# A change to a kernel

A Trainium2 kernel in raw Bass. Each change is traced through the code before it is run; then its result is given, and at the end why.

## The inputs

From the reference program:

~~~python
kernel_name = 'mk_xattn_ffn_d1_seqx_r8_2d0b1d'
~~~

The reference program's inputs, by name, type and shape:

~~~text
x: float32 [64, 64, 256]
ctx_2048: float32 [64, 64, 256]
_lenS2: int32 [64]
L0_xattn_w_q: float32 [256, 256]
L0_xattn_b_q: float32 [256]
L0_xattn_w_k: float32 [256, 256]
L0_xattn_b_k: float32 [256]
L0_xattn_w_v: float32 [256, 256]
L0_xattn_b_v: float32 [256]
L0_xattn_w_k_img: float32 [256, 256]
L0_xattn_b_k_img: float32 [256]
L0_xattn_w_v_img: float32 [256, 256]
L0_xattn_b_v_img: float32 [256]
L0_xattn_w_o: float32 [256, 256]
L0_xattn_b_o: float32 [256]
L0_xattn_g_q: float32 [256]
L0_xattn_g_k: float32 [256]
L0_xattn_g_k_img: float32 [256]
L0_ffn_gate_w: float32 [32, 256]
L0_ffn_Rg: float32 [128, 256]
L0_ffn_Ru: float32 [128, 256]
L0_ffn_Rd: float32 [128, 176]
L0_ffn_Ug: float32 [32, 128, 128]
L0_ffn_Cg: float32 [32, 176, 128]
L0_ffn_Uu: float32 [32, 128, 128]
L0_ffn_Cu: float32 [32, 176, 128]
L0_ffn_Ud: float32 [32, 128, 128]
L0_ffn_Cd: float32 [32, 256, 128]
L0_ffn_s_Rg: float32 [128, 256]
L0_ffn_s_Ug: float32 [128, 128]
L0_ffn_s_Cg: float32 [352, 128]
L0_ffn_s_Ru: float32 [128, 256]
L0_ffn_s_Uu: float32 [128, 128]
L0_ffn_s_Cu: float32 [352, 128]
L0_ffn_s_Rd: float32 [128, 352]
L0_ffn_s_Ud: float32 [128, 128]
L0_ffn_s_Cd: float32 [256, 128]
~~~

## The kernel

This version passes the check below. Parts that the changes do not touch are left out, as marked.

~~~python
from contextlib import ExitStack
import numpy as np
import concourse.bass as bass
from concourse import mybir
F32 = mybir.dt.float32
BF16 = mybir.dt.bfloat16
I32 = mybir.dt.int32
U32 = mybir.dt.uint32
ALU = mybir.AluOpType
ACT = mybir.ActivationFunctionType
AX = mybir.AxisListType
P = 128
BATCH, SEQ, DIM = 64, 64, 256
TOKENS = BATCH * SEQ
TILES = TOKENS // P
# ... lines 16 to 22 stand in the diff
HALF = INNER // 2
SHARED = 2 * INNER
SCH = 3
SLAST = SHARED - 2 * P
SPAD = SCH * P
CAP = TOKENS + P
ETILES = (TOKENS * TOPK + EXPERTS * (P - 1)) // P + 1
DUMP = EXPERTS * CAP
FULL = TOKENS * TOPK // P
SPARE = ETILES - FULL
LN_EPS, RMS_EPS = 1e-5, 1e-6
ROW = DIM + 1
RAW = 2 * (RANK + INNER) + RANK + DIM
def live(i, n):
    return not isinstance(i, int) or 0 <= i < n
def past(i, k):
    return not isinstance(i, int) or i >= k
def landed(i, ring, slot, per=16):
    return (i - slot) * (per // ring) + per
# ... lines 42 to 53 left out
def build(nc, a):
    ctx = ExitStack()
    with ctx:
# ... lines 57 to 68 left out
        ident = sb("ident", [P, P])
# ... lines 70 to 73 left out
        headmask = sb("headmask", [P, GH])
# ... lines 75 to 78 left out
        wkv = sb("wkv", [P, CH, 2 * DIM])
        wo = sb("wo", [P, CH, DIM])
        bq = sb("bq", [P, DIM])
        bk = sb("bk", [P, DIM])
# ... lines 83 to 97 left out
        bank03 = ps("bank03", [P, 4, 512])
        bank4, bank5, bank6, bank7 = (ps(f"bank{k}", [P, 512]) for k in range(4, 8))
        loads_first = [(ident, "ident"), (wq, "wq"), (bq, "bq")]
        loads_next = [(wkv, "wkv"), (bk, "bk"), (gq, "gq"), (gk, "gk"), (headmask, "headmask"), (ones, "ones"),
# ... lines 102 to 108 left out
        def entries(engine, part, first, count, top, why):
            src = part[0:1, first:first + count] if isinstance(first, int) else part[0:1, bass.ds(first, count)]
            return nc.values_load_multi_w_load_instructions(
                src, engines=[engine], min_val=0, max_val=top, skip_runtime_bounds_check_because=why)[1]
        with ExitStack() as cx:
# ... lines 114 to 126 left out
            ctxt = asb("ctxt", [P, 2, CH, P])
# ... lines 128 to 133 left out
            qb = asb("qb", [P, 2, DIM])
            kb = asb("kb", [P, 2, DIM])
# ... lines 136 to 138 left out
            v17 = asb("v17", [P, 2, 2, PAIRS, HD + 1])
            v2 = asb("v2", [P, 2, 2, 2, PAIRS, HD + 1])
            qt = asb("qt", [P, 2, CH, P])
            ktm = asb("ktm", [P, 2, 2 * CH, GH, SEQ])
            smax = asb("smax", [P, 2, GROUPS, CH * GH])
            prob = asb("prob", [P, 2, PAIRS, P])
            probt = asb("probt", [P, 2, PAIRS, P])
            rsum = asb("rsum", [P, 2, PAIRS, 2])
# ... lines 147 to 153 left out
            xn2 = asb("xn2", [P, 2, DIM])
            xn2t = asb("xn2t", [P, 2, CH, P])
            rgu = asb("rgu", [P, 2, TOPK, ROW])
            top8 = asb("top8", [P, 2, 8])
            rgl = asb("rgl", [P, 2, DIM + EXPERTS])
            ntop = asb("ntop", [P, 2, 1])
            top8i = asb("top8i", [P, 2, 8], U32)
            topif = asb("topif", [P, 2, TOPK])
            egate = asb("egate", [P, 2, EXPERTS])
            etop = asb("etop", [P, 2, TOPK])
            zsum = asb("zsum", [P, 2, 2])
            wden = asb("wden", [P, 2, 2])
            chosen = asb("chosen", [P, 2, TOPK, EXPERTS])
            member = asb("member", [P, 2, EXPERTS], BF16)
            free = asb("free", [P, EXPERTS])
            rowof = asb("rowof", [P, 2, EXPERTS])
# ... lines 170 to 178 stand in the diff
            c_ps = bank5[:, 448:448 + EXPERTS]
            o_ps = bank5[:, 0:PAIRS * 2 * (HD + 1)].rearrange("p (g r d) -> p g r d", g=PAIRS, r=2)
            x2t_ps = bank6[:, 0:DIM]
            rgl_ps = bank6[:, 0:DIM + EXPERTS]
            xnt_ps = bank7[:, 0:DIM].rearrange("p (c t) -> p c t", c=CH)
            q_ps = bank7[:, 0:DIM]
            up_ps = bank7[:, 0:2 * INNER]
            down_ps = bank6[:, 0:DIM]
            ld_x, ld_ctx, ld_xres, v2_in, st_x1, st_x2t, sc_out = (
                [asem(f"{n}{k}") for k in range(2)]
                for n in ("ld_x", "ld_ctx", "ld_xres", "v2_in", "st_x1", "st_x2t", "sc_out"))
            ld_raw = [asem(f"ld_raw{k}") for k in range(2)]
            down_psum, down_kept, up_psum, up_kept = (asem(n) for n in ("down_psum", "down_kept", "up_psum", "up_kept"))
            st_fill = asem("st_fill")
            rows_done = asem("rows_done")
            ld_first, ld_next, ld_then, ld_shared = (
# ... lines 195 to 201 left out
            xnt_psum, xnt_done, q_psum, kv_psum = (asem(n) for n in ("xnt_psum", "xnt_done", "q_psum", "kv_psum"))
            qb_done, kb_done, v_done, ssq_done, msq_done, rqk_done, kn_done = (
                asem(n) for n in ("qb_done", "kb_done", "v_done", "ssq_done", "msq_done", "rqk_done", "kn_done"))
            qkt_psum, ktm_done, s_psum, smax_done, ssub_done, prob_done = (
                asem(n) for n in ("qkt_psum", "ktm_done", "s_psum", "smax_done", "ssub_done", "prob_done"))
# ... lines 207 to 220 left out
            ctx_t = a["ctxt"].rearrange("p c (t k) -> t p c k", k=P)
# ... lines 222 to 239 left out
            def at_step(s, n):
                return isinstance(s, int) and s == n
            with nc.Block() as block:
                @block.sync
                def _(sp):
                    def constants(loads, done):
                        for tile, name in loads:
                            src = a[name].broadcast_to([P, DIM]) if name in ("bq", "bk", "bo") else a[name]
                            sp.dma_start(tile[:], src).then_inc(done, 16)
                    def body(s, ph):
                        i, b = s, ph % 2
                        if live(i, TILES):
                            if past(i, 2):
                                sp.wait_ge(xn1_done, i - 1)
                            sp.dma_start(xin[:, b, :], at(x_t, i)).then_inc(ld_x[b], 16)
                        if at_step(s, 0):
                            constants(loads_first, ld_first)
                        if live(i, TILES):
                            if past(i, 2):
                                sp.wait_ge(kv_psum, i - 1)
                            src = ctx_t[i] if isinstance(i, int) else \
                                ctx_t[bass.ds(i, 1), :, :, :].rearrange("t p c k -> (t p) c k")
                            sp.dma_start(ctxt[:, b, :, :], src).then_inc(ld_ctx[b], 16)
                        if at_step(s, 0):
                            constants(loads_next, ld_next)
                        i, b = s - 2, ph % 2
                        if live(i, TILES):
                            if past(i, 2):
# ... lines 268 to 274 left out
                        if live(i, TILES):
                            sp.wait_ge(v_done, i + 1)
                            if past(i, 2):
                                sp.wait_ge(o_psum, i - 1)
                            for n in range(2):
                                for r in range(2):
                                    sp.dma_start(v2[SEQ * r:SEQ * (r + 1), b, n, r, :, :],
                                                 v17[SEQ * n:SEQ * (n + 1), b, r, :, :]).then_inc(v2_in[b], 16)
# ... lines 283 to 288 left out
                        if live(e, EXPERTS):
                            if past(e, 2):
                                sp.wait_ge(up_psum, e - 1)
                            sp.dma_start(raw[:, b, :], at(a["raw"], e)).then_inc(ld_raw[b], 16)
                        if at_step(s, 0):
                            constants(loads_then, ld_then)
                        if at_step(s, TILES):
# ... lines 296 to 313 left out
                def _(pe):
# ... lines 315 to 323 left out
                    def p_turn(s, ph, r):
# ... lines 325 to 327 left out
                        if r == 0:
                            pe.wait_ge(prob_done, i + 1)
                            if past(i, 1):
                                pe.wait_ge(x1_done, i)
                        else:
                            pe.wait_ge(pt0_done, i + 1)
                        for k in range(4):
                            blk = 4 * r + k
                            m = nc.tensor.transpose(pt_ps[:, k, :], prob[:, b, blk, :], ident[:, :])
                        m.then_inc(pt_psum, 1)
                    def p_times_v(s, ph):
                        i, b = s - 3, (ph - 3) % 2
                        if not live(i, TILES):
                            return
                        pe.wait_ge(pt1_done, i + 1)
                        if live(s - 6, TILES):
# ... lines 344 to 351 stand in the diff
                                                     v2[:, b, n, :, pair, :], start=True, stop=True)
                        m.then_inc(o_psum, 1)
                    def x_turn(s, ph):
                        i, b = s - 1, (ph - 1) % 2
                        if not live(i, TILES):
                            return
                        pe.wait_ge(xn1_done, i + 1)
                        if live(s - 2, EXPERTS):
                            pe.wait_ge(up_kept, s - 1)
                        for c in range(CH):
                            m = nc.tensor.transpose(xnt_ps[:, c, :], xn1[:, b, c * P:(c + 1) * P], ident[:, :])
                        m.then_inc(xnt_psum, 1)
                    def q_in(s, ph):
                        i, b = s - 1, (ph - 1) % 2
                        if not live(i, TILES):
                            return
                        pe.wait_ge(xnt_done, i + 1)
                        for c in range(CH):
                            m = nc.tensor.matmul(q_ps, xn1t[:, b, c, :], wq[:, c, :], start=(c == 0), stop=(c == CH - 1))
                        m.then_inc(q_psum, 1)
                    def kv_in(s, ph):
                        i, b = s - 1, (ph - 1) % 2
                        if not live(i, TILES):
# ... lines 375 to 386 stand in the diff
                        if not live(i, TILES):
# ... lines 388 to 405 stand in the diff
                            return
# ... lines 407 to 414 stand in the diff
                    def x2_turn(s, ph):
                        i, b = s - 4, ph % 2
                        if not live(i, TILES):
                            return
                        pe.wait_ge(xn2_done, i + 1)
                        if past(i, 1):
                            pe.wait_ge(rgu_done, i)
                        if live(s - 1, EXPERTS):
                            pe.wait_ge(down_kept, s)
                        for c in range(CH):
                            m = nc.tensor.transpose(x2t_ps[:, c * P:(c + 1) * P], xn2[:, b, c * P:(c + 1) * P], ident[:, :])
                        m.then_inc(x2t_psum, 1)
                    def rgu_in(s, ph):
                        i, b = s - 4, ph % 2
                        if not live(i, TILES):
# ... lines 430 to 434 left out
                    def o_turn(s, ph):
# ... lines 436 to 439 left out
                        for c in range(CH):
                            m = nc.tensor.transpose(pt_ps[:, c, :], on[:, b, c * P:(c + 1) * P], ident[:, :])
# ... lines 442 to 450 left out
                    def down_product(s, ph):
                        e, b = s - 1, (ph - 1) % 2
                        if not live(e, EXPERTS):
                            return
                        if live(s - 5, TILES):
                            pe.wait_ge(rgu_done, s - 4)
                        pe.wait_ge(ld_raw[b], landed(e, 2, b))
                        nc.tensor.matmul(down_ps, raw[:, b, o_ud:o_ud + RANK], raw[:, b, o_cd:o_cd + DIM],
                                         start=True, stop=True).then_inc(down_psum, 1)
                    def up_products(s, ph):
                        e, b = s - 1, (ph - 1) % 2
                        if not live(e, EXPERTS):
                            return
                        if live(s - 1, TILES):
                            pe.wait_ge(qb_done, s)
                        nc.tensor.matmul(up_ps[:, 0:INNER], raw[:, b, o_ug:o_ug + RANK],
                                         raw[:, b, o_cg:o_cg + INNER], start=True, stop=True)
                        nc.tensor.matmul(up_ps[:, INNER:2 * INNER], raw[:, b, o_uu:o_uu + RANK],
                                         raw[:, b, o_cu:o_cu + INNER], start=True, stop=True).then_inc(up_psum, 1)
                    def bias_product():
                        pe.wait_ge(set_up, 2 + CH)
                        pe.wait_ge(ld_then, 16 * len(loads_then))
                        for c in range(CH):
                            m = nc.tensor.matmul(bank4[:, 0:DIM], bv_cols[:, c, :], wo[:, c, :],
                                                 start=(c == 0), stop=(c == CH - 1))
                        m.then_inc(bias_psum, 1)
                    def body(s, ph):
                        if at_step(s, 1):
                            pe.wait_ge(ld_first, 16 * len(loads_first))
                        if at_step(s, 3):
# ... lines 481 to 492 stand in the diff
                        p_times_v(s, ph)
                        rgu_in(s, ph)
                        o_turn(s, ph)
                        up_products(s, ph)
                        rank(s, ph)
                        project(s, ph)
                        if at_step(s, 2):
                            bias_product()
                    run(pe, body)
                    pe.wait_ge(rgu_done, TILES)
                    pe.wait_ge(found_done, 1)
                    for k in range(2):
                        m = nc.tensor.matmul(bank6[0:1, k * P:(k + 1) * P], found[:, k:k + 1],
                                             ident[:, :], start=True, stop=True)
                    m.then_inc(found_psum, 1)
                    pe.wait_ge(ld_shared, 4 * 16)
                    nc.tensor.matmul(bank03[:, 0, 0:SHARED], sraw[:, s_ug:s_ug + RANK], sraw[:, s_cg:s_cg + SHARED],
                                     start=True, stop=True)
                    nc.tensor.matmul(bank03[:, 1, 0:SHARED], sraw[:, s_uu:s_uu + RANK], sraw[:, s_cu:s_cu + SHARED],
                                     start=True, stop=True)
                    nc.tensor.matmul(bank03[:, 2, 0:DIM], sraw[:, s_ud:s_ud + RANK], sraw[:, s_cd:s_cd + DIM],
                                     start=True, stop=True).then_inc(sh_psum, 1)
                @block.scalar
                def _(act):
                    act.wait_ge(preset, 3)
                    def p_keep(s, ph, r, done):
                        i, b = s - 3, (ph - 3) % 2
                        if not live(i, TILES):
                            return
                        act.wait_ge(pt_psum, 2 * i + r + 1)
                        nc.scalar.activation(probt[:, b, 4 * r:4 * r + 4, :], pt_ps, ACT.Copy).then_inc(done, 1)
                    def body(s, ph):
                        if at_step(s, 2):
                            act.wait_ge(set_up, 2 + CH)
                        i, b = s - 1, (ph - 1) % 2
# ... lines 528 to 533 stand in the diff
                        i, b = s - 2, ph % 2
# ... lines 535 to 546 stand in the diff
                        p_keep(s, ph, 1, pt1_done)
                        if live(e, EXPERTS):
                            nc.scalar.activation(col(down_w, e), down_ps, ACT.Copy).then_inc(down_kept, 1)
                        i, b = s - 4, ph % 2
                        if live(i, TILES):
                            act.wait_ge(x2t_psum, i + 1)
                            if past(i, 2):
                                act.wait_ge(st_x2t[b], landed(i, 2, b) - 16)
                            nc.scalar.activation(xn2t[:, b, :, :].rearrange("p c t -> p (c t)"), x2t_ps,
                                                 ACT.Copy).then_inc(x2t_done, 1)
                        i, b = s - 1, (ph - 1) % 2
                        if live(i, TILES):
                            act.wait_ge(qb_done, i + 1)
                            if past(i, 1):
                                act.wait_ge(ssq_done, 2 * i)
                            nc.scalar.activation(squares[:, :], qb[:, b, :], ACT.Square,
                                                 accum_out=ssq[:, b, 0:1]).then_inc(ssq_done, 1)
                            act.wait_ge(kb_done, i + 1)
# ... lines 565 to 576 stand in the diff
                            nc.scalar.activation(egate[:, b, :], rgl[:, b, DIM:DIM + EXPERTS], ACT.Exp, bias=ntop[:, b, :],
                                                 accum_out=zsum[:, b, 0:1]).then_inc(gexp_done, 1)
                            nc.scalar.activation(etop[:, b, :], top8[:, b, 0:TOPK], ACT.Exp, bias=ntop[:, b, :],
                                                 accum_out=zsum[:, b, 1:2]).then_inc(gexp_done, 1)
                            act.wait_ge(rgu_done, i + 1)
                            if past(i, 2):
                                act.wait_ge(sc_out[b], landed(i, 2, b, 64) - 64)
                            nc.scalar.activation(rgu[:, b, :, 0:DIM],
                                                 rgl[:, b, 0:DIM].unsqueeze(1).broadcast_to([P, TOPK, DIM]), ACT.Copy)
                            nc.scalar.activation(rgu[:, b, :, DIM:ROW].rearrange("p k o -> p (k o)"), col(names, i),
                                                 ACT.Copy).then_inc(rows_done, 1)
                        i, b = s - 3, (ph - 3) % 2
                        if live(i, TILES):
                            act.wait_ge(ot_psum, i + 1)
                            nc.scalar.activation(ot[:, b, :, :], pt_ps[:, 0:CH, :], ACT.Copy).then_inc(ot_done, 1)
                        e = s - 1
# ... lines 593 to 595 left out
                        if live(i, TILES):
                            act.wait_ge(rgu_psum, i + 1)
                            if past(i, 2):
                                act.wait_ge(topi_done, i - 1)
                            nc.scalar.activation(rgl[:, b, :], rgl_ps, ACT.Copy).then_inc(rgu_done, 1)
                        if live(e, EXPERTS):
                            nc.scalar.activation(col(up_w, e), up_ps, ACT.Copy).then_inc(up_kept, 1)
                        i, b = s - 2, ph % 2
                        if live(i, TILES):
                            act.wait_ge(ssub_done, i + 1)
                            pb = prob[:, b, :, :].rearrange("p q k -> p (q k)")
# ... lines 607 to 609 left out
                def _(pool):
# ... lines 611 to 618 left out
                    def body(s, ph):
# ... lines 620 to 635 left out
                        if live(i, TILES):
                            if past(i, 2):
                                pool.wait_ge(x1_done, i - 1)
                            if at_step(s, 3):
                                pool.wait_ge(bo_done, 1)
                            pool.wait_ge(ld_xres[b], landed(i, 2, b))
                            nc.gpsimd.tensor_tensor(xrb[:, b, :], xres[:, b, :], bo[:, :], ALU.add).then_inc(xrb_done, 1)
# ... lines 643 to 652 left out
                def _(dve):
                    nc.vector.memset(mhalf[:, :], -0.5).then_inc(preset, 1)
                    nc.vector.memset(v17[:, :, :, :, :], 1.0).then_inc(preset, 1)
                    nc.vector.memset(v2[:, :, :, :, :, :], 0.0).then_inc(preset, 1)
                    def rank_keep(s, ph):
# ... lines 658 to 662 left out
                        nc.vector.tensor_tensor(rowof[:, b, :], r_ps, free[:, :], ALU.add).then_inc(rowof_done, 1)
                        nc.vector.tensor_tensor(free[:, :], c_ps, free[:, :], ALU.add).then_inc(free_done, 1)
                    def slot_rows(s, ph):
# ... lines 666 to 669 left out
                        nc.vector.tensor_tensor(picked[:, b, :, :], chosen[:, b, :, :],
                                                rowof[:, b, :].unsqueeze(1).broadcast_to([P, TOPK, EXPERTS]),
                                                ALU.mult).then_inc(picked_done, 1)
                        dve.wait_ge(picked_done, i + 1)
                        nc.vector.tensor_reduce(slotf[:, b, :], picked[:, b, :, :], AX.X, ALU.add).then_inc(slotf_done, 1)
                        dve.wait_ge(slotf_done, i + 1)
                        if past(i, 2):
                            dve.wait_ge(sc_out[b], landed(i, 2, b, 64) - 64)
                        nc.vector.tensor_copy(sloti[:, b, :], slotf[:, b, :]).then_inc(sloti_done, 1)
                    def norm1_stats(s, ph):
# ... lines 680 to 682 left out
                        dve.wait_ge(ld_x[b], landed(i, 2, b))
                        nc.vector.bn_stats(stats[:, b, :], xin[:, b, :]).then_inc(ln1_st, 1)
                    def norm1_mean(s, ph):
# ... lines 686 to 688 left out
                        q_bias(s, ph)
                        if not live(i, TILES):
                            return
                        nc.vector.bn_aggr(mean1[:, b, :], stats[:, b, :]).then_inc(ln1_mv, 1)
                        dve.wait_ge(ln1_mv, i + 1)
                        nc.vector.tensor_scalar(mean1[:, b, 1:2], mean1[:, b, 1:2], LN_EPS, None, ALU.add)\
                            .then_inc(ln1_ve, 1)
                    def norm1(s, ph):
                        i, b = s, ph % 2
                        if not live(i, TILES):
                            return
                        dve.wait_ge(ln1_rstd, i + 1)
                        nc.vector.tensor_scalar(xn1[:, b, :], xin[:, b, :], mean1[:, b, 0:1], rstd1[:, b, :],
                                                ALU.subtract, ALU.mult).then_inc(xn1_done, 1)
                    def soft_max(s, ph):
                        i, b = s - 2, ph % 2
# ... lines 705 to 723 stand in the diff
                            return
# ... lines 725 to 737 stand in the diff
                            return
                        dve.wait_ge(o_psum, i + 1)
                        nc.vector.reciprocal(rsum[:, b, :, :], o_ps[:, :, :, HD]).then_inc(rsum_done, 1)
                        dve.wait_ge(rsum_done, i + 1)
                        ov = on[:, b, :].rearrange("p (g r d) -> p (g r) d", g=PAIRS, r=2)
                        nc.vector.tensor_tensor(
                            ov, o_ps[:, :, :, 0:HD].rearrange("p g r d -> p (g r) d"),
                            rsum[:, b, :, :].rearrange("p g r -> p (g r)").unsqueeze(2).broadcast_to([P, HEADS, HD]),
                            ALU.mult).then_inc(on_done, 1)
                    def mean_square(s, ph):
                        i, b = s - 1, (ph - 1) % 2
                        if not live(i, TILES):
                            return
                        dve.wait_ge(ssq_done, 2 * i + 2)
                        nc.vector.tensor_scalar(ssq[:, b, :], ssq[:, b, :], 1.0 / DIM, RMS_EPS, ALU.mult, ALU.add)\
                            .then_inc(msq_done, 1)
                    def k_norm(s, ph):
# ... lines 755 to 758 left out
                        nc.vector.tensor_scalar(kb[:, b, :], kb[:, b, :], rqk[:, b, 1:2], None, ALU.mult)\
# ... lines 760 to 771 left out
                    def choose(s, ph):
# ... lines 773 to 781 left out
                        if live(i, TILES):
                            dve.wait_ge(topif_done, i + 1)
                            nc.vector.tensor_tensor(chosen[:, b, :, :],
                                                    eiota[:, :].unsqueeze(1).broadcast_to([P, TOPK, EXPERTS]),
                                                    topif[:, b, :].unsqueeze(2).broadcast_to([P, TOPK, EXPERTS]),
                                                    ALU.is_equal).then_inc(chosen_done, 1)
                        if live(j, TILES):
                            dve.wait_ge(ln2_mv, j + 1)
                            nc.vector.tensor_scalar(mean2[:, d, 1:2], mean2[:, d, 1:2], LN_EPS, None, ALU.add)\
                                .then_inc(ln2_ve, 1)
                        if live(i, TILES):
                            dve.wait_ge(chosen_done, i + 1)
                            nc.vector.tensor_reduce(member[:, b, :], chosen[:, b, :, :].rearrange("p k e -> p e k"),
                                                    AX.X, ALU.max).then_inc(member_done, 1)
                    def gate_weights(s, ph):
# ... lines 797 to 800 left out
                        nc.vector.scalar_tensor_tensor(out=wden[:, b, 0:1], in0=zsum[:, b, 0:1], scalar=1e-20,
                                                       in1=zsum[:, b, 1:2], op0=ALU.mult, op1=ALU.add)\
# ... lines 803 to 807 left out
                    def residual(s, ph):
# ... lines 809 to 813 left out
                        if past(i, 2):
                            dve.wait_ge(st_x1[b], landed(i, 2, b) - 16)
                        nc.vector.tensor_tensor(x1[:, b, :], y_ps, xrb[:, b, :], ALU.add).then_inc(x1_done, 1)
                        dve.wait_ge(x1_done, i + 1)
                        nc.vector.bn_stats(stats2[:, b, :], x1[:, b, :]).then_inc(ln2_st, 1)
                    def norm2(s, ph):
# ... lines 820 to 823 left out
                        nc.vector.tensor_scalar(xn2[:, b, :], x1[:, b, :], mean2[:, b, 0:1], rstd2[:, b, :],
                                                ALU.subtract, ALU.mult).then_inc(xn2_done, 1)
                    def set_up_biases():
# ... lines 827 to 829 left out
                        nc.vector.tensor_scalar(gqk[:, :], gqk[:, :], float(HD) ** -0.5, None, ALU.mult)\
                            .then_inc(set_up, 1)
                        for c in range(CH):
                            nc.vector.tensor_scalar(bv_cols[:, c, :], ones[:, :], bv[:, c:c + 1], None, ALU.mult)\
                                .then_inc(set_up, 1)
                    def body(s, ph):
                        if at_step(s, 1):
                            dve.wait_ge(ld_first, 16 * len(loads_first))
                        if at_step(s, 2):
                            set_up_biases()
                        if at_step(s, 3):
                            dve.wait_ge(ld_then, 16 * len(loads_then))
                            nc.vector.tensor_copy(tri_h[:, :], tri[:, :]).then_inc(halves_done, 1)
                            nc.vector.tensor_copy(ones_h[:, :], ones[:, :]).then_inc(halves_done, 1)
                            nc.vector.tensor_copy(free[:, :], ebase[:, :]).then_inc(free_done, 1)
                            dve.wait_ge(bias_psum, 1)
# ... lines 846 to 852 stand in the diff
                        soft(s, ph)
                        norm1(s, ph)
                        k_norm(s, ph)
                        gate_top(s, ph)
                        if not live(s - 4, TILES):
                            rank_keep(s, ph)
# ... lines 859 to 864 stand in the diff
                    done = [0]
                    def step(ins):
                        ins.then_inc(chain, 1)
                        done[0] += 1
                        dve.wait_ge(chain, done[0])
                    step(nc.vector.memset(table[:, :, :], 0))
                    dve.wait_ge(ld_no, 16)
                    dve.wait_ge(free_done, TILES + 1)
                    step(nc.vector.tensor_tensor(total_f[:, :], free[:, :], ebase[:, :], ALU.subtract))
                    step(nc.vector.tensor_copy(total_i[:, :], total_f[:, :]))
                    step(nc.vector.tensor_scalar(tiles_i[:, :], total_i[:, :], 7, None, ALU.logical_shift_right))
                    step(nc.vector.tensor_copy(tiles_f[:, :], tiles_i[:, :]))
                    step(nc.vector.tensor_tensor_scan(ends[:, :], ones[:, 0:EXPERTS], tiles_f[:, :], 0.0,
                                                      ALU.mult, ALU.add))
                    step(nc.vector.tensor_tensor(over[:, :], ends[:, :], tile_no[:, 0:1].broadcast_to([P, EXPERTS]),
                                                 ALU.is_le))
                    step(nc.vector.tensor_tensor(skipped[:, :], over[:, :], tiles_f[:, :], ALU.mult))
                    step(nc.vector.tensor_reduce(owner[:, :], over[:, :], AX.X, ALU.add))
                    step(nc.vector.tensor_reduce(start[:, :], skipped[:, :], AX.X, ALU.add))
                    step(nc.vector.tensor_tensor(start[:, :], tile_no[:, 0:1], start[:, :], ALU.subtract))
                    step(nc.vector.tensor_scalar(start[:, :], start[:, :], float(P), None, ALU.mult))
                    nc.vector.tensor_scalar(found[:, 0:1], owner[:, :], float(EXPERTS - 1), None, ALU.min)
                    step(nc.vector.scalar_tensor_tensor(out=row[:, :], in0=owner[:, :], scalar=float(CAP),
                                                        in1=start[:, :], op0=ALU.mult, op1=ALU.add))
# ... lines 889 to 892 left out
                    nc.vector.scalar_tensor_tensor(out=table[:, 1, LOOK + FULL:LOOK + ETILES], in0=tiles_f[0:1, :],
                                                   scalar=float(P), in1=ebase[0:1, :], op0=ALU.mult, op1=ALU.add)
# ... lines 895 to 900 left out
                    nc.vector.tensor_copy(sup_w[:, 0, 0:SHARED], bank03[:, 0, 0:SHARED])
                    nc.vector.tensor_copy(sup_w[:, 1, 0:SHARED], bank03[:, 1, 0:SHARED])
                    step(nc.vector.tensor_copy(sdown_w[:, :], bank03[:, 2, 0:DIM]))
        with ExitStack() as cx:
# ... lines 905 to 919 left out
            xgt_ps = bank03[:, 0, 0:2 * P]
            ht_ps = [bank03[0:HALF, 1, 0:2 * P], bank7[0:HALF, 0:2 * P]]
            gu_ps = [bank03[:, 2 + k, 0:2 * INNER] for k in range(2)]
# ... lines 923 to 954 left out
            part = esb("part", [P, 2, 2, DIM])
            acc = esb("acc", [P, 2, 3, DIM])
            rt_ps = bank03[:, 0, 0:2 * P]
            g_ps = bank03[:, 1, 0:SPAD]
            u_ps = bank03[:, 2, 0:SPAD]
            srt_ps = bank03[:, 3, 0:P]
# ... lines 961 to 971 left out
            with nc.Block() as block:
                @block.sync
                def _(sp):
                    first = [None]
                    def expert(s, ph):
                        fill_tail(sp, mybir.EngineType.SP, s, 0)
                        i, b = s, ph % AHEAD
                        if live(i, N):
# ... lines 980 to 983 left out
                            if past(i, AHEAD):
# ... lines 985 to 992 left out
                    def combine(s, ph):
                        i, b = s, ph % DEPTH
                        if live(i, TILES):
                            if past(i, DEPTH):
# ... lines 997 to 1000 left out
                        if live(i, TILES):
                            if past(i, DEPTH):
# ... lines 1003 to 1017 left out
                def _(pe):
                    owners = [None]
                    def expert(s, ph):
# ... lines 1021 to 1028 left out
                        if live(i, N):
                            pe.wait_ge(rdt_done, i + 1)
                            if past(i, 2):
# ... lines 1032 to 1035 left out
                        if live(i, N):
                            pe.wait_ge(ht_done, i + 1)
                            if past(i, 1):
# ... lines 1039 to 1044 left out
                        if live(i, N):
                            pe.wait_ge(h_done, i + 1)
                            for c in range(2):
                                m = nc.tensor.transpose(ht_ps[b][:, c * P:(c + 1) * P],
                                                        h[:, b, c * HALF:(c + 1) * HALF], ident[:, :])
# ... lines 1050 to 1059 left out
                        if live(i, N):
                            b = (ph - TURN) % AHEAD
                            pe.wait_ge(ld_xg[b], landed(i, AHEAD, b))
                            if past(i, 1):
                                pe.wait_ge(xgt_done, i)
                            for c in range(2):
                                m = nc.tensor.transpose(xgt_ps[:, c * P:(c + 1) * P],
                                                        xg[:, b, c * P:(c + 1) * P], ident[:, :])
                            m.then_inc(xgt_psum, 1)
                    run_experts(pe, expert)
                    def combine(s, ph):
                        i, b = s - 4, ph % 2
                        if live(i, TILES):
                            if past(i, 2):
# ... lines 1074 to 1097 left out
                        if live(i, TILES):
                            d = (ph - 1) % DEPTH
                            pe.wait_ge(ld_x2t[d], landed(i, DEPTH, d))
# ... lines 1101 to 1107 left out
                def _(act):
                    def expert(s, ph):
                        i, b = s - RDOWN, (ph - RDOWN) % 2
                        if live(i, N):
                            act.wait_ge(rd_psum, i + 1)
                            nc.scalar.activation(rdt[:, b, :], rd_ps, ACT.Copy).then_inc(rdt_done, 1)
# ... lines 1114 to 1118 left out
                        if live(i, N):
                            act.wait_ge(xgt_psum, i + 1)
                            nc.scalar.activation(xgt[:, b, :, :].rearrange("p c t -> p (c t)"), xgt_ps, ACT.Copy)\
                                .then_inc(xgt_done, 1)
                    run_experts(act, expert)
                    def combine(s, ph):
                        i, b = s - 3, (ph - 3) % 2
                        if live(i, TILES):
                            act.wait_ge(srt_psum, i + 1)
                            nc.scalar.activation(srt[:, b, :], srt_ps, ACT.Copy).then_inc(srt_done, 1)
# ... lines 1129 to 1134 left out
                        if live(i, TILES):
                            act.wait_ge(rt_psum, i + 1)
                            nc.scalar.activation(rt[:, b, :, :].rearrange("p c t -> p (c t)"), rt_ps, ACT.Copy)\
# ... lines 1138 to 1140 left out
                def _(pool):
                    def expert(s, ph):
                        fill_tail(pool, mybir.EngineType.Pool, s, EXPERTS // 2)
                        i, b = s - LAG, (ph - LAG) % RING
                        if live(i, N):
                            if past(i, RING):
# ... lines 1147 to 1154 left out
                    def combine(s, ph):
                        i, b, d = s - 4, ph % 2, ph % DEPTH
                        if live(i, TILES):
                            pool.wait_ge(wts_done, i + 1)
                            pool.wait_ge(ld_got[d], landed(i, DEPTH, d))
                            nc.gpsimd.tensor_tensor(scaled[:, b, :, :], got[:, d, 0:2, :],
                                                    wts[:, d, 0:2].unsqueeze(2).broadcast_to([P, 2, DIM]), ALU.mult)\
                                .then_inc(scaled_done, 1)
                            if past(i, 2):
                                pool.wait_ge(sum_done, 3 * (i - 1))
                            pool.wait_ge(scaled_done, i + 1)
                            nc.gpsimd.tensor_tensor(part[:, b, 0, :], scaled[:, b, 0, :], scaled[:, b, 1, :], ALU.add)\
                                .then_inc(part_done, 1)
                            pool.wait_ge(ld_x1[d], landed(i, DEPTH, d))
                            pool.wait_ge(part_done, 2 * i + 1)
                            nc.gpsimd.tensor_tensor(part[:, b, 1, :], part[:, b, 0, :], xr1[:, d, :], ALU.add)\
# ... lines 1171 to 1173 left out
                def _(dve):
                    def expert(s, ph):
                        i, b = s - DOWN, (ph - DOWN) % 2
                        if live(i, N):
                            o = (ph - DOWN) % RING
                            dve.wait_ge(ye_psum, i + 1)
                            if past(i, RING):
                                dve.wait_ge(st_y[o], landed(i, RING, o) - 16)
# ... lines 1182 to 1195 left out
                        if live(i, N):
                            dve.wait_ge(xgt_psum, i + 1)
                            if past(i, AHEAD):
# ... lines 1199 to 1201 left out
                    def combine(s, ph):
# ... lines 1203 to 1210 left out
                        if live(i, TILES):
                            if past(i, 2):
                                o = (ph - 6) % DEPTH
                                dve.wait_ge(st_out[o], landed(i - 2, DEPTH, o))
                            dve.wait_ge(part_done, 2 * i + 2)
                            dve.wait_ge(sy_psum, i + 1)
                            nc.vector.tensor_tensor(acc[:, b, 0, :], sy_ps[b], part[:, b, 1, :], ALU.add)\
                                .then_inc(sum_done, 1)
                            for k in range(2):
                                dve.wait_ge(sum_done, 3 * i + k + 1)
                                nc.vector.scalar_tensor_tensor(
                                    out=acc[:, b, k + 1, :], in0=got[:, d, 2 + k, :], scalar=wts[:, d, 2 + k:3 + k],
                                    in1=acc[:, b, k, :], op0=ALU.mult, op1=ALU.add).then_inc(sum_done, 1)
# ... lines 1224 to 1228 left out
def kernel(**inputs):
# ... lines 1230 to 1242 left out
    wv = get["xattn_w_v_img"].reshape(PAIRS, 2, HD, DIM).transpose(1, 0, 2, 3).reshape(DIM, DIM)
    t = lambda n: get["ffn_" + n].transpose(0, 2, 1)
    index = np.arange(P)
    arrays = {
        "x": x,
        "ctxt": ctx.T.reshape(CH, P, TOKENS).transpose(1, 0, 2),
        "ident": np.eye(P, dtype=np.float32),
        "tri": (index[:, None] < index[None, :]).astype(np.float32),
        "ones": np.ones((P, P), np.float32),
        "headmask": ((index[:, None] // HD) % GH == np.arange(GH)[None, :]).astype(np.float32),
# ... lines 1253 to 1259 left out
        "wkv": np.concatenate([rows(get["xattn_w_k_img"]), rows(wv)], axis=2),
        "wo": rows(get["xattn_w_o"]),
        "bq": get["xattn_b_q"][None], "bk": get["xattn_b_k_img"][None], "bo": get["xattn_b_o"][None],
# ... lines 1263 to 1280 left out
    return r.results[0]["out"].reshape(BATCH, SEQ, DIM)
~~~

## The check

Each version is built for the chip and then run in the instruction-level simulator with its race detector on. The run must end, and the outputs must be finite and agree with the reference within bounds. A version can fail by a data race, a semaphore race, a deadlock, NaN or inf, wrong values, a read of memory that it has not written, or a refusal by the build. The simulator fills memory that was never written with NaN and refuses most reads of bytes that still belong to an earlier tile. The race detector takes semaphore waits and drains, with what follows from them, as order. Queue order serves between TensorE's matmuls and transposes, except in the row-tile case below; on another engine it does not order a compute instruction's write after an earlier compute instruction's read, whatever the distance. It also counts as data races, when nothing orders them, two engines on one PSUM bank and 32-partition quadrant, reads included; two matmuls from different row tiles of one tiling mode into one bank and quadrant; and two Pool instructions in which different Q7 cores both read or both write the same 16 partitions, the cores being counted from each operand's start partition. A wait on an engine's compute instruction covers its earlier compute instructions. Most reads of SBUF or PSUM bytes last written under another tensor's name are refused, padding included.

## Change 1, to the kernel above

~~~diff
--- before.py
+++ after.py
@@ -16,7 +16,8 @@
 CH = DIM // P
 HEADS, HD = 16, 16
 PAIRS = HEADS // 2
-GROUPS, GH = 2, 4
+GROUPS, GH = 4, 2
+STRIP = P // GROUPS
 EXPERTS, TOPK = 32, 4
 RANK = 128
 INNER = 176
@@ -170,9 +171,11 @@
             picked = asb("picked", [P, 2, TOPK, EXPERTS])
             slotf = asb("slotf", [P, 2, TOPK])
             sloti = asb("sloti", [P, 2, TOPK], I32)
-            s_ps = bank03[:, 0:GROUPS, :]
-            kv_ps = bank03[:, 2, :]
-            qkt_ps = bank03[:, 3, :].rearrange("p (c t) -> p c t", c=2 * CH)
+            s_ps = bank03[:, 0:GROUPS, 0:DIM]
+            k_ps = bank03[:, 0, DIM:2 * DIM]
+            v_ps = bank03[:, 1, DIM:2 * DIM]
+            qt_ps = bank03[:, 2, DIM:2 * DIM].rearrange("p (c t) -> p c t", c=CH)
+            kt_ps = bank03[:, 3, DIM:2 * DIM].rearrange("p (c t) -> p c t", c=CH)
             y_ps = bank4[:, DIM:2 * DIM]
             pt_ps = bank4[:, :].rearrange("p (c t) -> p c t", c=4)
             r_ps = bank5[:, 480:480 + EXPERTS]
@@ -344,8 +347,8 @@
                             pe.wait_ge(free_done, s - 4)
                         pe.wait_ge(v2_in[b], landed(i, 2, b, 64))
                         for blk in range(PAIRS):
-                            group, c, hp = blk // 4, blk // 2 % 2, blk % 2
-                            pair = PAIRS // CH * c + GH // 2 * group + hp
+                            group, c = blk // CH, blk % CH
+                            pair = PAIRS // CH * c + group
                             for n in range(2):
                                 m = nc.tensor.matmul(o_ps[SEQ * n:SEQ * (n + 1), pair, :, :],
                                                      probt[:, b, blk, SEQ * n:SEQ * (n + 1)],
@@ -375,12 +378,13 @@
                             return
                         if at_step(s, 1):
                             pe.wait_ge(ld_next, 16 * len(loads_next))
-                        if past(i, 1):
-                            pe.wait_ge(kb_done, i)
-                            pe.wait_ge(v_done, i)
+                        if past(i, 2):
+                            pe.wait_ge(ssub_done, i - 1)
                         pe.wait_ge(ld_ctx[b], landed(i, 2, b))
-                        for c in range(CH):
-                            m = nc.tensor.matmul(kv_ps, ctxt[:, b, c, :], wkv[:, c, :], start=(c == 0), stop=(c == CH - 1))
+                        for part, k in ((k_ps, 0), (v_ps, DIM)):
+                            for c in range(CH):
+                                m = nc.tensor.matmul(part, ctxt[:, b, c, :], wkv[:, c, k:k + DIM],
+                                                     start=(c == 0), stop=(c == CH - 1))
                         m.then_inc(kv_psum, 1)
                     def qk_turn(s, ph):
                         i, b = s - 2, ph % 2
@@ -388,18 +392,21 @@
                             return
                         pe.wait_ge(qb_done, i + 1)
                         pe.wait_ge(kn_done, i + 1)
+                        if past(i, 1):
+                            pe.wait_ge(ssub_done, i)
                         for c in range(CH):
-                            nc.tensor.transpose(qkt_ps[:, c, :], qb[:, b, c * P:(c + 1) * P], ident[:, :])
+                            nc.tensor.transpose(qt_ps[:, c, :], qb[:, b, c * P:(c + 1) * P], ident[:, :])
                         for c in range(CH):
-                            m = nc.tensor.transpose(qkt_ps[:, CH + c, :], kb[:, b, c * P:(c + 1) * P], ident[:, :])
+                            m = nc.tensor.transpose(kt_ps[:, c, :], kb[:, b, c * P:(c + 1) * P], ident[:, :])
                         m.then_inc(qkt_psum, 1)
                     def scores_ready(s, ph):
                         i = s - 2
                         if not live(i, TILES):
                             return
                         pe.wait_ge(ktm_done, i + 1)
-                        if past(i, 1):
-                            pe.wait_ge(ssub_done, i)
+                        if live(i + 1, TILES):
+                            pe.wait_ge(kb_done, i + 2)
+                            pe.wait_ge(v_done, i + 2)
                     def scores(s, ph):
                         i, b = s - 2, ph % 2
                         if not live(i, TILES):
@@ -407,8 +414,8 @@
                         for c in range(CH):
                             for n in range(2):
                                 for g in range(GROUPS):
-                                    feats = slice(64 * g, 64 * (g + 1))
-                                    m = nc.tensor.matmul(s_ps[SEQ * n:SEQ * (n + 1), g, c * 256:(c + 1) * 256],
+                                    feats = slice(STRIP * g, STRIP * (g + 1))
+                                    m = nc.tensor.matmul(s_ps[SEQ * n:SEQ * (n + 1), g, c * P:(c + 1) * P],
                                                          qt[feats, b, c, SEQ * n:SEQ * (n + 1)],
                                                          ktm[feats, b, 2 * c + n, :, :], start=True, stop=True)
                         m.then_inc(s_psum, 1)
@@ -481,12 +488,12 @@
                             pe.wait_ge(bo_done, 1)
                             pe.wait_ge(halves_done, 2)
                         x_turn(s, ph)
+                        kv_in(s, ph)
                         down_product(s, ph)
                         qk_turn(s, ph)
                         p_turn(s, ph, 0)
                         q_in(s, ph)
                         p_turn(s, ph, 1)
-                        kv_in(s, ph)
                         scores_ready(s, ph)
                         x2_turn(s, ph)
                         scores(s, ph)
@@ -528,6 +535,13 @@
                         if live(i, TILES):
                             act.wait_ge(xnt_psum, i + 1)
                             nc.scalar.activation(xn1t[:, b, :, :], xnt_ps, ACT.Copy).then_inc(xnt_done, 1)
+                            act.wait_ge(kv_psum, i + 1)
+                            if past(i, 2):
+                                act.wait_ge(v2_in[b], landed(i, 2, b, 64) - 64)
+                            nc.scalar.activation(
+                                v17[:, b, :, :, 0:HD],
+                                v_ps.rearrange("p (r g d) -> p r g d", r=2, g=PAIRS),
+                                ACT.Copy).then_inc(v_done, 1)
                         e = s - 1
                         if live(e, EXPERTS):
                             act.wait_ge(down_psum, e + 1)
@@ -535,12 +549,12 @@
                         if live(i, TILES):
                             act.wait_ge(qkt_psum, i + 1)
                             for c in range(CH):
-                                nc.scalar.activation(qt[:, b, c, :], qkt_ps[:, c, :], ACT.Copy,
+                                nc.scalar.activation(qt[:, b, c, :], qt_ps[:, c, :], ACT.Copy,
                                                      scale=gqk[:, c:c + 1])
                         p_keep(s, ph, 0, pt0_done)
                         i, b = s - 2, ph % 2
                         if live(i, TILES):
-                            kt = qkt_ps[:, CH:2 * CH, :].rearrange("p c (n k) -> p (c n) k", n=2)
+                            kt = kt_ps.rearrange("p c (n k) -> p (c n) k", n=2)
                             for g in range(GH):
                                 m = nc.scalar.activation(ktm[:, b, :, g, :], kt, ACT.Copy, scale=headmask[:, g:g + 1])
                             m.then_inc(ktm_done, 1)
@@ -565,12 +579,6 @@
                             act.wait_ge(ssq_done, 2 * i + 1)
                             nc.scalar.activation(squares[:, :], kb[:, b, :], ACT.Square,
                                                  accum_out=ssq[:, b, 1:2]).then_inc(ssq_done, 1)
-                            if past(i, 2):
-                                act.wait_ge(v2_in[b], landed(i, 2, b, 64) - 64)
-                            nc.scalar.activation(
-                                v17[:, b, :, :, 0:HD],
-                                kv_ps[:, DIM:2 * DIM].rearrange("p (r g d) -> p r g d", r=2, g=PAIRS),
-                                ACT.Copy).then_inc(v_done, 1)
                         i, b = s - 5, (ph - 5) % 2
                         if live(i, TILES):
                             act.wait_ge(ntop_done, i + 1)
@@ -705,19 +713,18 @@
                         if not live(i, TILES):
                             return
                         dve.wait_ge(s_psum, i + 1)
-                        sv = s_ps.rearrange("p g (h k) -> p (g h) k", k=SEQ)
-                        mv = smax[:, b, :, :].rearrange("p g h -> p (g h)")
-                        nc.vector.tensor_reduce(mv, sv, AX.X, ALU.max).then_inc(smax_done, 1)
+                        nc.vector.tensor_reduce(smax[:, b, :, :], s_ps.rearrange("p g (h k) -> p g h k", k=SEQ),
+                                                AX.X, ALU.max).then_inc(smax_done, 1)
                     def soft(s, ph):
                         i, b = s - 2, ph % 2
                         if not live(i, TILES):
                             return
-                        sv = s_ps.rearrange("p g (h k) -> p (g h) k", k=SEQ)
-                        mv = smax[:, b, :, :].rearrange("p g h -> p (g h)")
                         dve.wait_ge(smax_done, i + 1)
                         nc.vector.tensor_tensor(
-                            prob[:, b, :, :].rearrange("p q (r k) -> p (q r) k", r=2), sv,
-                            mv.unsqueeze(2).broadcast_to([P, HEADS, SEQ]), ALU.subtract).then_inc(ssub_done, 1)
+                            prob[:, b, :, :].rearrange("p (g c) (r k) -> p g (c r) k", c=CH, r=2),
+                            s_ps.rearrange("p g (h k) -> p g h k", k=SEQ),
+                            smax[:, b, :, :].unsqueeze(3).broadcast_to([P, GROUPS, CH * GH, SEQ]),
+                            ALU.subtract).then_inc(ssub_done, 1)
                     def q_bias(s, ph):
                         i, b = s - 1, (ph - 1) % 2
                         if not live(i, TILES):
@@ -725,13 +732,13 @@
                         dve.wait_ge(q_psum, i + 1)
                         nc.vector.tensor_tensor(qb[:, b, :], q_ps, bq[:, :], ALU.add).then_inc(qb_done, 1)
                     def k_bias(s, ph):
-                        i, b = s - 1, (ph - 1) % 2
-                        if not live(i, TILES):
-                            return
-                        if at_step(s, 1):
+                        i, b = s, ph % 2
+                        if not live(i, TILES):
+                            return
+                        if at_step(s, 0):
                             dve.wait_ge(ld_next, 16 * len(loads_next))
                         dve.wait_ge(kv_psum, i + 1)
-                        nc.vector.tensor_tensor(kb[:, b, :], kv_ps[:, 0:DIM], bk[:, :], ALU.add).then_inc(kb_done, 1)
+                        nc.vector.tensor_tensor(kb[:, b, :], k_ps, bk[:, :], ALU.add).then_inc(kb_done, 1)
                     def o_norm(s, ph):
                         i, b = s - 3, (ph - 3) % 2
                         if not live(i, TILES):
@@ -846,7 +853,6 @@
                             nc.vector.tensor_tensor(bo[:, :], bank4[:, 0:DIM], bo[:, :], ALU.add).then_inc(bo_done, 1)
                         norm1_stats(s, ph)
                         norm1_mean(s, ph)
-                        k_bias(s, ph)
                         soft_max(s, ph)
                         mean_square(s, ph)
                         o_norm(s, ph)
@@ -859,6 +865,7 @@
                         residual(s, ph)
                         choose(s, ph)
                         gate_weights(s, ph)
+                        k_bias(s, ph)
                         norm2(s, ph)
                         slot_rows(s, ph)
                     run(dve, body)
~~~

### Trace

1. Hunks in order.
   - Constants: GROUPS 4, GH 2, STRIP = 32. `headmask` is [P,2] and `ktm` is [P,2,4,2,64]. `smax` keeps 16 values a side.
   - PSUM views: `s_ps` is banks 0-3, columns 0-255. `k_ps`, `v_ps`, `qt_ps` and `kt_ps` are columns 256-511 of banks 0, 1, 2, 3.
   - `p_times_v`: new blk-to-pair map.
   - `kv_in`: waits `ssub_done` instead of `kb_done`/`v_done`, and makes two products.
   - `qk_turn`: gains a `ssub_done` wait. `scores_ready` trades its own for `kb_done`, `v_done`.
   - `scores`: four 32-row strips.
   - PE body: `kv_in` moves to just after `x_turn`.
   - ACT: the v copy moves to the front of the step, and the `qt`/`kt` sources are renamed.
   - DVE: `soft_max` and `soft` use 4-D views. `k_bias` takes tile s instead of s-1 and moves from early in the body to after `gate_weights`.

2. Does the head mapping still hold? Chunk c carries heads 8c..8c+7, and strip g heads 8c+2g and 8c+2g+1. Scores write bank g, columns 128c..128c+127, as (r,k). `soft` stores them at blk = 2g+c, and `p_times_v` reads group = blk//2, c = blk%2, pair = 4c+g. Pair 4c+g holds exactly heads 8c+2g and +1. For blk 5: g=2, c=1, pair 6, heads 12 and 13. The values agree. `headmask` on the host uses GH, so it selects (index//16)%2.

3. Are the score matmuls legal across row tiles? Operands start at partitions 0, 32, 64, 96, the row positions the Trainium skill allows for TensorE. Outputs start at partition 0 or 64 with 64 partitions. Row tile g writes only bank g, so two row tiles never share a bank. N is 2*64 = 128. Each matmul has start and stop, so no partial sum is exposed to bit clearing. In `kv_in` the two k products run back to back in bank 0, then the two v products in bank 1, so neither group's bits are cleared midway.

4. Shapes of `soft`: the output view is g stride 256, (c r) stride 64 count 4, k stride 1. The source is strides 512, 64, 1, and the max is broadcast on k. That is three free dims; `s3s3d3_tt` is three 3-D patterns, and partitions are counted separately. Only one tensor comes from PSUM. `smax` and `prob` are SBUF.

5. Banks 0 and 1 at a middle step, s = 10. `kv_in` (tile 9) waits `ssub_done` >= 8, which is tile 7, the last tile whose scores were issued. Is the earlier k/v read covered? `scores_ready` at s = 9 (i = 7) waited `kb_done` >= 9 and `v_done` >= 9, which is tile 8. Scores of tile 8 at s = 10 wait `kb_done` >= 10 and `v_done` >= 10, so both readers are finished before the banks are rewritten.

6. First trip: `kv_in` at s = 2 (tile 1) has no `ssub_done` wait, and no `scores_ready` ran at s = 1. What orders it after tile 0's k and v reads? `x_turn` waits `xn1_done` >= 2, issued by DVE in step 1, after `k_bias` of tile 0 in step 0. It also waits `up_kept` >= 1, which ACT issues in step 1 after the v copy. Both reads are covered.

7. Banks 2 and 3: `qk_turn` waits `ssub_done` >= i, so DVE has left them. `ktm_done` covers ACT's `qt` and `ktm` copies before scores. Last tile 31 at s = 33 relies on `kb_done` >= 32, already waited at s = 32.

8. `kb` reuse: `k_bias` in DVE step s overwrites the side of tile s-2. `soft_max` earlier in that step waits `s_psum` >= s-1, after PE's transposes of tile s-2. ACT's square is covered by the previous step's `ssq_done` wait.

9. `k_bias` is now a wait in DVE step s for `kv_psum` >= s+1, which PE produces in its step s+1. Does PE need anything from DVE beyond that point to get there? Generic step: `x_turn` needs `xn1_done` >= s+1, and `norm1` precedes `k_bias`. `up_kept` is ACT's. `ssub_done` >= s-1 comes from `soft` in DVE step s, also earlier. Step 0 works: DVE waits `kv_psum` >= 1, and PE step 1 needs only loads and `xn1_done` >= 1.

10. The one-off steps need the same question. PE's body opens with `if at_step(s, 3):` and then `pe.wait_ge(bo_done, 1)` and `pe.wait_ge(halves_done, 2)`, all before `x_turn(s, ph)` and `kv_in(s, ph)`. Who increments them? DVE, under its own `if at_step(s, 3):`: the `tri_h` and `ones_h` copies give `halves_done`, and `nc.vector.tensor_tensor(bo[:, :], bank4[:, 0:DIM], bo[:, :], ALU.add).then_inc(bo_done, 1)` gives `bo_done`. These stand at the head of DVE step 3.

11. Run by hand:
    - PE finishes step 1 with `kv_psum` = 1 and step 2 with `kv_psum` = 2.
    - DVE step 1's `k_bias` needs `kv_psum` >= 2, supplied by PE step 2.
    - DVE step 2 reaches `k_bias` with i = 2; `dve.wait_ge(kv_psum, i + 1)` asks for 3.
    - The third increment is `kv_in` for i = s - 1 = 2, in PE step 3.
    - PE step 3 stands first at `bo_done` >= 1, while it is 0.
    - That increment is in DVE step 3, behind the `k_bias` wait in DVE's own stream.

    Neither wait can be met: PE needs DVE step 3, and DVE step 2 needs PE step 3. Could `run` skip these steps? TILES is 32 and both one-off blocks are keyed on the same integer s = 3, so neither stream reorders around them. The old `k_bias` at DVE step 2 took tile 1, available from PE step 2, so the cycle comes with the shift.

12. Remaining places: the ACT v copy at the front waits `v2_in` of tile s-3, whose DMAs need `v_done` >= s-2 and `o_psum` >= s-4, both from earlier steps. Some of SP's lines are left out, but no printed wait closes a loop there. The tail writes to bank03 follow `rgu_done` at TILES.

13. Weighing: mapping, banks and buffer reuse close on printed waits. The circular wait between `bo_done` and `kv_psum` >= 3 occurs on every schedule, at the third trip, before any output exists. The forecast is a deadlock.

Verdict before the run: it deadlocks (chance of passing: 3 in 100).

### Result

The version deadlocked.

~~~text
DeadlockException: Deadlock detected!
simulate(): machine quiescent with 14 timeline(s) still parked — deadlock:
  Core 0: PE waits for DVE, DVE waits for PE.
  The program has branches, so an instruction said to be still to come may never run.
  Core 0: PE is stuck at I-384 (EventSemaphore, just before kernel.py:365): bo_done (Sem128) is 0 and must be >= 1. DVE I-2117 (TensorTensor, kernel.py:853) would add 1, but comes 4 instructions after I-2111, where DVE is stuck.
  Core 0: DVE is stuck at I-2111 (TensorTensor, kernel.py:741): kv_psum (Sem140) is 2 and must be >= 3. PE I-
~~~

## Trying a fix

Step 11 found this cycle: PE's message line shows `bo_done` 0 against 1, and DVE's shows `kv_psum` 2 against 3 before its cut. The step-3 waits guard bank4 and later rank work, so they can follow `kv_in` and precede `p_turn`.

~~~diff
--- before.py
+++ after.py
@@ -485,9 +485,9 @@
                         if at_step(s, 1):
                             pe.wait_ge(ld_first, 16 * len(loads_first))
+                        x_turn(s, ph)
+                        kv_in(s, ph)
                         if at_step(s, 3):
                             pe.wait_ge(bo_done, 1)
                             pe.wait_ge(halves_done, 2)
-                        x_turn(s, ph)
-                        kv_in(s, ph)
                         down_product(s, ph)
                         qk_turn(s, ph)
~~~

PE step 3 can now issue the third `kv_psum`, which releases DVE into step 3 and `bo_done`. `x_turn` writes bank7 and `kv_in` banks 0 and 1, each behind its own waits; bank4 is still guarded before `p_turn`. The residual risk is a second fault that the deadlock hid: the tile of `norm2` is left out, and neither the four-strip scores nor the moved readers have run to the end. Chance of passing: 84 in 100.

The patched version passed the check.

The pass confirms the diagnosed cycle and the cure: the step-3 waits keep their counts and still precede every `p_turn` write to bank 4. No part of the change is given up. `down_product` and `qk_turn` stay behind the waits although they write other banks. That `halves_done` serves `rank` is a guess at left-out lines. The run shows that no further fault was hidden in the simulator; the patched version was not run on a chip.

## Why change 1 failed

Each engine runs its stream in order, so a wait at the head of a step also holds back the semaphore increments behind it. Before the change, `k_bias` took tile s-1, so DVE step 2 asked only for what PE step 2 had supplied.

A chip would hang too (not run): the engines' streams meet only through semaphores, and the Trainium skill's page "Debugging Trainium Hangs" lists an unsatisfiable set of waits as a usual cause.

The trace in hindsight. The forecast was right. Step 10 raised the one-off waits and step 11 decided it. Step 9 is narrow: for the generic step it checks only waits up to `kv_in`, not the rest of the preceding PE step, and it passes over `up_kept` as "ACT's" without following what ACT waits for; parts of those bodies are left out. The run of the patched version settles that no further cycle arises there, and supports the closures on head mapping, strips, banks and buffer reuse in steps 2 to 8 and 12 for the simulator. It does not show them on a chip.

To carry over. When a consumer in a software-pipelined loop is moved one tile ahead, find where the producer's stream supplies its new wait and follow every wait in front of that place, the one-off `at_step` waits included. A generic middle step does not show the one-off waits.
